# A change to a kernel

A Trainium2 kernel in raw Bass. Each change is traced through the code before it is run; then its result is given, and at the end why.

## The kernel

This version passes the check below. Parts that the changes do not touch are left out, as marked.

~~~python
from contextlib import ExitStack
import concourse.bass as bass
from concourse import mybir
ACT = mybir.ActivationFunctionType
ALU = mybir.AluOpType
AX = mybir.AxisListType
F32 = mybir.dt.float32
I32 = mybir.dt.int32
U32 = mybir.dt.uint32
def build_recommender(
    nc, user_dense, user_id, item_id, item_category, item_dur_bkt, item_dense, history_seq,
    user_W, item_W, cat_W, dur_W, hist_W, aW0, ab0, aW1, ab1, aW2, ab2,
    mW0, mb0, mW1, mb1, mW2, mb2, out,
):
    P = 128
    BATCH, HISTORY = history_seq.shape
    TILES = BATCH // P
    D = hist_W.shape[1]
    LAST = hist_W.shape[0] - 1
    LAST_KEY = float(-LAST)
    A0, A1 = aW0.shape[1], aW1.shape[1]
    UNIT = 8
    SLOTS = 2
    HALF = UNIT // 2
    N = HALF * P
    BLOCK = SLOTS * UNIT
    BLOCKS = -(-HISTORY // BLOCK)
    COLS = BLOCKS * BLOCK
    HEAD = 4
    LEAST = (HEAD - 1) * BLOCK
    WHOLE = HEAD - 2
    PARTIAL_START = WHOLE * BLOCK
    PARTIAL_UNITS = (HEAD - WHOLE) * SLOTS
    PARTIAL_COLUMNS = PARTIAL_UNITS * UNIT
    REST_START = HEAD * BLOCK
    C_DIM, DUR_DIM = cat_W.shape[1], dur_W.shape[1]
# ... lines 37 to 43 stand in the diff
    X_HI = D + DENSE
    CD_AT = -(-X_HI // 32) * 32
    CD = C_DIM + DUR_DIM
    X_K = CD_AT + CD
    ACT_COUNTS = 3
    AHEAD = 2
    CAT_CHUNKS = -(-cat_W.shape[0] // P)
    CHUNKS = CAT_CHUNKS + 1
# ... lines 52 to 54 left out
    UNITS = HEAD * SLOTS
# ... lines 56 to 62 left out
    with ctx:
        def sb(name, shape, dt=F32):
            return ctx.enter_context(nc.sbuf_tensor(name, shape, dt))
        def bank(name):
            return ctx.enter_context(nc.psum_tensor(name, [P, N], F32))
        def sem(name):
            return ctx.enter_context(nc.semaphore(name))
        def slot_sems(name):
            return [sem(f"{name}_{s}") for s in range(SLOTS)]
        ids = sb("ids", [P, 4, TILES], I32)
# ... lines 73 to 79 stand in the diff
        unsorted = sb("unsorted", [P, HISTORY])
        top = sb("top", [P, SLOTS, UNIT])
        keys_sorted = sb("keys_sorted", [P, TILES + 2, COLS])
        index_head = sb("index_head", [P, HEAD, BLOCK], U32)
        index_rest = sb("index_rest", [P, BLOCK], U32)
        index_rest_sorted = sb("index_rest_sorted", [P, 2, COLS - REST_START], U32)
# ... lines 86 to 94 stand in the diff
        tile_starts = sb("tile_starts", [P, TILES + AHEAD + 1])
        order_keys = sb("order_keys", [P, TILES])
# ... lines 97 to 100 left out
        rank = sb("rank", [P, TILES])
        rank_in = sb("rank_in", [P, TILES + AHEAD + 1, TILES])
# ... lines 103 to 109 stand in the diff
        back_values = sb("back_values", [P, TILES, TILES])
        back_below = sb("back_below", [P, TILES])
        own_most = sb("own_most", [1, TILES], I32)
        needed = sb("needed", [1, TILES + 3], I32)
# ... lines 114 to 141 left out
        last_score = sb("last_score", [P, TILES])
# ... lines 143 to 149 left out
        fixed = sb("fixed", [P, BLOCK], I32)
        fixed_scores = sb("fixed_scores", [P, BLOCK])
        neg_max = sb("neg_max", [P, 1])
        weighted = sb("weighted", [P, D + 1, E_COLS])
# ... lines 154 to 160 stand in the diff
        row_numbers = sb("row_numbers", [P, CAT_CHUNKS])
        cd_rows = sb("cd_rows", [P, CHUNKS, CD])
        ids_diagonal = sb("ids_diagonal", [P, 2, P])
        one_hot = sb("one_hot", [P, CHUNKS, P])
        xT_hi = sb("xT_hi", [X_K, (TILES + AHEAD) * P])
# ... lines 166 to 168 left out
        neg_mbias2 = sb("neg_mbias2", [P, 1])
# ... lines 170 to 172 left out
        hist_flat = hist[:, :, :, :].rearrange("p u c d -> p (u c d)")
        signs = hist_flat[:, 0:TILES * HISTORY].rearrange("p (t c) -> p t c", t=TILES)
# ... lines 175 to 181 stand in the diff
        p_xT = [p_misc[:, 0:P], p_misc[:, P:2 * P]]
# ... lines 183 to 192 stand in the diff
        history_loaded = sem("history_loaded")
        attention_weights_loaded = sem("attention_weights_loaded")
# ... lines 195 to 200 left out
        numbers_step = sem("numbers_step")
# ... lines 202 to 206 left out
        beaten_summed = sem("beaten_summed")
# ... lines 208 to 219 stand in the diff
        places_ready = sem("places_ready")
        last_scores_ready = sem("last_scores_ready")
        fold_step = sem("fold_step")
        cleared = sem("cleared")
# ... lines 224 to 233 left out
        landed = [slot_sems(f"landed_{v}") for v in range(HEAD)]
        landed_rest = [slot_sems(f"landed_rest_{b}") for b in range(2)]
        rest_pooled = sem("rest_pooled")
# ... lines 237 to 242 stand in the diff
        pool_passed = sem("pool_passed")
# ... lines 244 to 252 left out
        scored = slot_sems("scored")
        last_step = sem("last_step")
        sort_step = sem("sort_step")
        dve_passed = sem("dve_passed")
        block_sorted = sem("block_sorted")
# ... lines 258 to 265 left out
        x_taken = sem("x_taken")
# ... lines 267 to 273 left out
        cd_copied = sem("cd_copied")
# ... lines 275 to 281 left out
        z_ready = sem("z_ready")
# ... lines 283 to 380 left out
        def _(pool):
# ... lines 382 to 385 left out
            nc.gpsimd.affine_select(out=identity[:, :], in_=identity[:, :], compare_op=ALU.not_equal, fill=1.0,
                                    base=0, pattern=[[-1, P]], channel_multiplier=1).then_inc(identity_step, 1)
            nc.gpsimd.memset(cd_rows[:, :, :], 0.0)
# ... lines 389 to 397 stand in the diff
            for t in range(TILES):
                pool.indirect_dma_start(
                    features[:, t, F_USER:F_USER + D], None, user_W,
                    bass.IndirectOffsetOnAxis(ap=ids_clamped[:, 1, t:t + 1], axis=0),
                ).then_inc(users_landed, 16)
            pool.wait_ge(ids_step, 2)
            for t in range(TILES):
                pool.indirect_dma_start(
# ... lines 406 to 416 stand in the diff
                        hist[:, unit, k, :], None, hist_W,
                        bass.IndirectOffsetOnAxis(ap=index[:, k:k + 1], axis=0),
                    ).then_inc(semaphore, 16)
            rest_count = pool.alloc_register("pool_rest_count")
# ... lines 421 to 438 stand in the diff
                    v, s = WHOLE + u // SLOTS, u % SLOTS
                    if start % BLOCK == 0:
                        pool.wait_ge(index_ready[v], t + 1)
                        pool.sem_inc(pool_passed, 1)
# ... lines 443 to 447 left out
                with pool.If(columns > PARTIAL_START):
                    pool.wait_ge(partial_pooled, t + 1)
                    pool.sem_inc(pool_passed, 1)
                    gather_columns(0)
                    with pool.If(columns > REST_START):
                        with pool.Fori(0, REST_PAIRS) as pair:
                            for b in range(2):
                                with pool.If(columns > pair * (2 * BLOCK) + (HEAD + b) * BLOCK):
# ... lines 456 to 458 left out
                                    pool.sem_inc(pool_passed, 1)
                                    for s in range(SLOTS):
# ... lines 461 to 471 stand in the diff
                act.dma_start(ids[:, n, :], per_row(table_ids)).then_inc(ids_loaded, 16)
# ... lines 473 to 483 stand in the diff
                last = nc.scalar.activation(wins[:, 1, j, :], p_order[1][:, :], ACT.Sign, bias=order_bias[:, j:j + 1],
# ... lines 485 to 490 stand in the diff
            act.wait_ge(last_l0, 1)
# ... lines 492 to 496 left out
            nc.scalar.activation(neg_mbias2[:, :], mbias2[:, :], ACT.Copy, scale=-1.0).then_inc(sigmoid_step, 1)
            act.wait_ge(needed_ready, 1)
            base = act.alloc_register("act_blocks")
# ... lines 500 to 513 left out
            def act_unit(g, s):
                act.wait_ge(layer0_done[s], g)
                act.wait_ge(transposed[s], g + 1)
                nc.scalar.activation(histT[:, s, :], p_T[:, :], ACT.Copy).then_inc(copied[s], 1)
# ... lines 518 to 522 left out
            def take_x(u, taken, first):
                if not first:
                    act.wait_ge(small_taken, taken)
# ... lines 526 to 534 stand in the diff
                    ins = nc.scalar.activation(ids_diagonal[:, n, :], identity[:, :], ACT.Copy, scale=small(place))
                ins.then_inc(diagonals_ready, 1)
            def copy_xT(u):
# ... lines 538 to 541 left out
                nc.scalar.activation(xT_hi[0:X_HI, at], p_xT[1][0:X_HI, :], ACT.Copy).then_inc(xT_copied, 1)
            def copy_cd(u):
# ... lines 544 to 546 left out
                nc.scalar.activation(xT_hi[CD_AT:X_K, at], p_cd, ACT.Copy).then_inc(cd_copied, 1)
            def copy_pool(t):
                act.wait_ge(pool_transposed, t + 2)
                nc.scalar.activation(poolT[:, :], p_poolT, ACT.Copy).then_inc(pool_copied, 1)
# ... lines 551 to 566 left out
            def prepare_xT(t):
                copy_pool(t)
                with act.If(t < TILES - AHEAD):
                    copy_xT(t + AHEAD)
# ... lines 571 to 616 left out
        def _(pe):
# ... lines 618 to 621 left out
            for h in range(2):
                for k in range(HALF):
                    j = h * HALF + k
# ... lines 625 to 639 stand in the diff
                    last = nc.tensor.transpose(p_items[c][0:D, k * P:(k + 1) * P], features[:, c * HALF + k, 0:D], identity[:, :])
                last.then_inc(items_transposed, 1)
            pe.wait_ge(fold_step, 4)
            pe.wait_ge(itemT_copied, 2)
            for h in range(2):
                last = nc.tensor.matmul(p_h1[h * A0:(h + 1) * A0, 0:1], w_hist[0:D, 0:A0], last_column[:, :],
                                        start=True, stop=True)
            last.then_inc(last_bias_summed, 1)
            pe.wait_ge(fold_step, 5)
            for h in range(2):
                last = nc.tensor.matmul(p_h0[h * A0:(h + 1) * A0, :], w_last[:, :], natural_itemT[:, h * N:(h + 1) * N],
                                        start=True, stop=True)
            last.then_inc(last_l0, 1)
# ... lines 653 to 658 stand in the diff
            last.then_inc(last_l2, 1)
            pe.wait_ge(last_scored, 1)
            pe.wait_ge(mlp_loaded, MLP_LOADS)
            pe.wait_ge(needed_ready, 1)
            base = pe.alloc_register("pe_blocks")
# ... lines 664 to 669 left out
            def layer2(s, g):
                pe.wait_ge(scored[s], g)
                pe.wait_ge(relu1_done[s], g + 1)
                for k in range(HALF):
                    last = nc.tensor.matmul(p_score[:, s * UNIT + 2 * k:s * UNIT + 2 * k + 2],
                                            h1[:, s, k * P:(k + 1) * P], w2[:, :], start=True, stop=True)
# ... lines 676 to 682 stand in the diff
                    last = nc.tensor.transpose(p_T[:, k * P:(k + 1) * P],
                                               hist[:, unit, 2 * k:2 * k + 2, :].rearrange("p c d -> p (c d)"), identity[:, :])
                last.then_inc(transposed[s], 1)
                layer1(1 - s, g)
                pe.wait_ge(relu0_done[1 - s], g + s)
                pe.sem_inc(pe_passed, 1)
# ... lines 689 to 705 stand in the diff
                pe.wait_ge(diagonals_ready, u + 1)
                pe.sem_inc(pe_passed, 1)
                nc.tensor.transpose(p_xT[0], x_now[:, 0:2 * D], identity[:, :])
                nc.tensor.transpose(p_xT[1][0:X_HI, :], x_now[:, 2 * D:2 * D + X_HI], identity[:, :])
                for n in range(2):
                    last = nc.tensor.matmul(p_ids[:, n * P:(n + 1) * P], ones[:, :], ids_diagonal[:, n, :],
                                            start=True, stop=True)
                last.then_inc(x_transposed, 1)
            def sum_cd(u):
                pe.wait_ge(one_hot_ready, u + 1)
                pe.sem_inc(pe_passed, 1)
                for c in range(CHUNKS):
                    last = nc.tensor.matmul(p_cd, cd_rows[:, c, :], one_hot[:, c, :], start=(c == 0), stop=(c == CHUNKS - 1))
                last.then_inc(cd_summed, 1)
# ... lines 720 to 726 left out
            def transpose_pool(t):
                pe.wait_ge(z_ready, t + 1)
# ... lines 729 to 731 left out
            def sum_m0(t):
                pe.wait_ge(pool_copied, t + 1)
                for m in range(M0 // P):
                    last = nc.tensor.matmul(p_m0[:, m * P:(m + 1) * P], mw0_pool[:, m * P:(m + 1) * P], poolT[:, :],
                                            start=False, stop=m == M0 // P - 1)
                last.then_inc(m0_summed, 1)
            def sum_m1(t):
                pe.wait_ge(m0_ready, t + 1)
                for m in range(M0 // P):
                    last = nc.tensor.matmul(p_m1, mw1[:, m, :], m0[:, m, :], start=(m == 0), stop=(m == M0 // P - 1))
                last.then_inc(m1_summed, 1)
# ... lines 743 to 757 stand in the diff
            def prepare_cd(t):
                with pe.If(t < TILES - AHEAD):
                    sum_cd(t + AHEAD)
                sum_m1(t)
# ... lines 762 to 776 stand in the diff
            transpose_x(1)
            pe.wait_ge(cd_copied, 1)
            sum_cd(1)
            start_m0(0)
            with pe.Fori(0, TILES) as t:
                columns = columns_of(pe, t + 1)
                before = pe.snap(base, min_val=1, max_val=TILES * BLOCKS + 1)
# ... lines 784 to 790 stand in the diff
                for s in range(SLOTS):
                    pe_unit(t, before + 1, s, WHOLE * SLOTS + s, rows_ready[s], t + 1)
                    steps[1, s](t)
# ... lines 794 to 825 left out
        def _(dve):
# ... lines 827 to 834 left out
            nc.vector.memset(last_row[:, D:], 1.0).then_inc(cleared, 1)
            nc.vector.memset(w_hist[:, :], 0.0).then_inc(weights_cleared, 1)
            nc.vector.memset(w_product[:, :], 0.0).then_inc(weights_cleared, 1)
            def clamp_ids(tables, step):
                for n, table, _ in tables:
                    last = nc.vector.tensor_scalar(ids_f[:, n, :], ids[:, n, :], 0.0, float(table.shape[0]), ALU.is_lt, ALU.mult)
                last.then_inc(clamp_step, 1)
                dve.wait_ge(clamp_step, step + 1)
                for n, table, _ in tables:
                    last = nc.vector.tensor_tensor(ids_f[:, n, :], ids_f[:, n, :], ids[:, n, :], ALU.add)
                last.then_inc(clamp_step, 1)
                dve.wait_ge(clamp_step, step + 2)
                for n, table, destination in tables:
                    last = nc.vector.tensor_scalar(destination, ids_f[:, n, :], 0.0, float(table.shape[0] - 1), ALU.max, ALU.min)
                return last
            dve.wait_ge(user_ids_loaded, 16)
# ... lines 851 to 861 stand in the diff
            dve.wait_ge(history_loaded, 16)
            for t in range(ACT_COUNTS, TILES):
                last = nc.vector.tensor_scalar(signs[:, t, :], history[:, t, :], float(LAST), 0.0, ALU.is_lt, ALU.add,
                                               accum_out=counts[:, t:t + 1])
            last.then_inc(counts_step, 1)
            dve.wait_ge(signs_summed, 1)
# ... lines 868 to 874 stand in the diff
            dve.wait_ge(ids_loaded, 16 * 3)
            clamp_ids([(2, cat_W, features[:, :, F_SMALL + CATEGORY]), (3, dur_W, features[:, :, F_SMALL + DURATION]),
                       (0, item_W, ids_clamped[:, 0, :])], 2).then_inc(ids_step, 1)
            dve.wait_ge(order_transposed[0], 1)
            for j in range(TILES):
                last = nc.vector.tensor_scalar(wins[:, 0, j, :], p_order[0][:, :], order_keys[:, j:j + 1], 0.0, ALU.is_gt, ALU.add,
                                               accum_out=beaten[:, j:j + 1])
            last.then_inc(rank_step, 1)
            dve.wait_ge(rank_step, 1)
            dve.wait_ge(beaten_summed, 1)
            nc.vector.scalar_tensor_tensor(out=rank[:, :], in0=beaten_signs[:, :], scalar=0.5, in1=beaten[:, :],
                                           op0=ALU.mult, op1=ALU.add).then_inc(rank_step, 1)
            dve.wait_ge(rank_step, 2)
            tile_by_place = [P, TILES + AHEAD + 1, TILES]
            nc.vector.tensor_tensor(rank_in[:, :, :], rank[:, :].unsqueeze(1).broadcast_to(tile_by_place),
# ... lines 890 to 932 stand in the diff
                nc.vector.tensor_copy(last_count[:, slot], last_sum[:, :])
                nc.vector.tensor_scalar(no_last[:, :], last_sum[:, :], 0.5, NO_MAX, ALU.is_lt, ALU.mult)
                nc.vector.scalar_tensor_tensor(out=with_last[:, :], in0=last_sum[:, :], scalar=0.5, in1=row_scores[:, slot],
                                               op0=ALU.is_gt, op1=ALU.mult).then_inc(last_step, 1)
                dve.wait_ge(last_step, u * 3 + 2)
                dve.sem_inc(dve_passed, 1)
                nc.vector.tensor_tensor(max_start[:, slot], with_last[:, :], no_last[:, :], ALU.add).then_inc(last_step, 1)
                dve.wait_ge(last_step, u * 3 + 3)
                dve.sem_inc(dve_passed, 1)
            def take_small(u):
# ... lines 943 to 950 stand in the diff
                                        ALU.is_equal).then_inc(small_taken, 1)
                dve.wait_ge(small_taken, u + 1)
                dve.sem_inc(dve_passed, 1)
            def mark_ids(u):
# ... lines 955 to 957 left out
                dve.sem_inc(dve_passed, 1)
                nc.vector.tensor_tensor(one_hot[:, 0:CAT_CHUNKS, :], p_ids[:, 0:P].unsqueeze(1).broadcast_to([P, CAT_CHUNKS, P]),
                                        row_numbers[:, :].unsqueeze(2).broadcast_to([P, CAT_CHUNKS, P]), ALU.is_equal)
                nc.vector.tensor_tensor(one_hot[:, CAT_CHUNKS, :], p_ids[:, P:2 * P], row_numbers[:, 0:1].broadcast_to([P, P]),
                                        ALU.is_equal).then_inc(one_hot_ready, 1)
            def mark_rows(u):
                slot = slice(u, u + 1) if isinstance(u, int) else bass.ds(u, 1)
                dve.wait_ge(features_summed, u)
                dve.sem_inc(dve_passed, 1)
                nc.vector.tensor_copy(p_rank.unsqueeze(1), rank_in[:, slot, :]).then_inc(rank_passed, 1)
                dve.wait_ge(rank_passed, u - (AHEAD - 1))
                dve.sem_inc(dve_passed, 1)
# ... lines 970 to 976 stand in the diff
                    dve.sem_inc(dve_passed, 1)
# ... lines 978 to 999 stand in the diff
                nc.vector.tensor_tensor(corner, corner, wd[h * D:(h + 1) * D, :], ALU.add).then_inc(fold_step, 1)
            for h in range(2):
                nc.vector.tensor_tensor(w_item[:, h * A0:(h + 1) * A0], wb[:, :], wd[0:D, :],
                                        ALU.subtract).then_inc(fold_step, 1)
            dve.wait_ge(fold_step, 4)
            nc.vector.scalar_tensor_tensor(out=w_last[:, :], in0=w_product[0:D, 0:A0], scalar=last_column[:, :],
                                           in1=w_item[:, 0:A0], op0=ALU.mult, op1=ALU.add).then_inc(fold_step, 1)
# ... lines 1007 to 1013 left out
            nc.vector.tensor_tensor(b_last[:, :], p_h1[:, 0:1], b0[:, :], ALU.add).then_inc(fold_step, 1)
# ... lines 1015 to 1044 left out
            FLASH_STEPS = 4
# ... lines 1046 to 1093 left out
            def finish_tile(t):
# ... lines 1095 to 1097 left out
                dve.sem_inc(dve_passed, 1)
                nc.vector.tensor_scalar(x_pool[:, :], pooled[:, 0:D], inv_sum[:, :], None, ALU.mult).then_inc(history_pooled, 1)
            def dve_unit(t, g, s, between):
                dve.wait_ge(copied[s], g + 1)
                nc.vector.tensor_tensor(
                    productT[:, s, :].rearrange("p (k b) -> p k b", k=HALF), p_T[:, :].rearrange("p (k b) -> p k b", k=HALF),
                    itemT[:, bass.ds(t * P, P)].unsqueeze(1).broadcast_to([2 * D, HALF, P]), ALU.mult).then_inc(product_ready[s], 1)
# ... lines 1105 to 1108 left out
            with dve.Fori(0, TILES) as t:
                columns, columns_next = (dve.snap(register, min_val=0, max_val=HISTORY) for register in columns_at)
                before = dve.snap(base, min_val=1, max_val=(TILES - 1) * BLOCKS + 1)
                sorted_before = dve.snap(before + blocks_of(columns))
# ... lines 1113 to 1119 stand in the diff
                    with dve.If(t < TILES - 1):
                        index_head_block(t + 1, 0, sorted_before)
                        sort_block(t + 1, 1, sorted_before + 1)
# ... lines 1123 to 1246 left out
~~~

## The check

Each version is built for the chip and then run in the instruction-level simulator with its race detector on. The run must end, and the outputs must be finite and agree with the reference within bounds. A version can fail by a data race, a semaphore race, a deadlock, NaN or inf, wrong values, a read of memory that it has not written, or a refusal by the build. The simulator fills memory that was never written with NaN and refuses most reads of bytes that still belong to an earlier tile.

## Change 1, to the kernel above

~~~diff
--- before.py
+++ after.py
@@ -37,7 +37,7 @@
     UD, ID = user_dense.shape[1], item_dense.shape[1]
     DENSE = UD + ID
     F_USER, F_DENSE, F_SMALL = D, 2 * D, 2 * D + DENSE
-    SMALL = ("category", "duration", "last_score", "row", "partition", "place")
+    SMALL = ("category", "duration", "last_score", "partition", "place")
     F_DIM = F_SMALL + len(SMALL)
     X_SMALL = F_SMALL + D
     M0, M1 = mW0.shape[1], mW1.shape[1]
@@ -73,7 +73,9 @@
         ids_f = sb("ids_f", [P, 4, TILES])
         ids_clamped = sb("ids_clamped", [P, 2, TILES], U32)
         history = sb("history", [P, TILES, HISTORY], I32)
-        record = sb("record", [P, HISTORY], I32)
+        record = sb("record", [P, TILES + AHEAD, HISTORY])
+        wraps = sb("wraps", [P, HISTORY])
+        is_zero = sb("is_zero", [P, HISTORY])
         wrapped = sb("wrapped", [P, HISTORY])
         is_rest = sb("is_rest", [P, HISTORY])
         last_sum = sb("last_sum", [P, 1])
@@ -86,9 +88,9 @@
         sign_bias = sb("sign_bias", [P, 1])
         sign_sums = sb("sign_sums", [P, ACT_COUNTS])
         counts = sb("counts", [P, TILES])
-        numbers_i = sb("numbers_i", [P, 4, TILES], I32)
-        numbers = sb("numbers", [P, 4, TILES])
-        places, row_numbers_here, partitions_here = numbers[:, 0, :], numbers[:, 1, :], numbers[:, 2, 0:1]
+        numbers_i = sb("numbers_i", [P, 3, TILES], I32)
+        numbers = sb("numbers", [P, 3, TILES])
+        places, rows_below = numbers[:, 0, :], numbers[:, 2, :]
         across_i = sb("across_i", [P, P], I32)
         across = sb("across", [P, P])
         tile_starts_i = sb("tile_starts_i", [P, TILES + AHEAD + 1], I32)
@@ -103,7 +105,6 @@
         first_rows = sb("first_rows", [P, TILES, TILES])
         first_counts = sb("first_counts", [P, TILES])
         row_one_hot = sb("row_one_hot", [P, 2, TILES, P])
-        record_rows = sb("record_rows", [P, AHEAD], U32)
         row_scores = sb("row_scores", [P, TILES + AHEAD])
         back_rows = sb("back_rows", [P, TILES + AHEAD, P])
         back_places = sb("back_places", [P, TILES + AHEAD, TILES])
@@ -154,7 +155,7 @@
         pooled = sb("pooled", [P, D + 1])
         inv_sum = sb("inv_sum", [P, 1])
         x_pool = sb("x_pool", [P, D])
-        features = sb("features", [P, TILES, F_DIM])
+        features = sb("features", [P, TILES, F_DIM + HISTORY])
         x_now = sb("x_now", [P, X_SMALL + len(SMALL)])
         ones = sb("ones", [P, P])
         row_numbers_i = sb("row_numbers_i", [P, CAT_CHUNKS], I32)
@@ -175,7 +176,7 @@
         natural_itemT = histT[0:D, :, :].rearrange("d s n -> d (s n)")
         def small(n):
             return x_now[:, X_SMALL + n:X_SMALL + n + 1]
-        CATEGORY, DURATION, LAST_SCORE, ROW, PARTITION, PLACE = range(len(SMALL))
+        CATEGORY, DURATION, LAST_SCORE, PARTITION, PLACE = range(len(SMALL))
         p_T, p_h0, p_h1 = bank("p_T"), bank("p_h0"), bank("p_h1")
         p_score, p_e = bank("p_score"), bank("p_e")
         p_misc, p_misc2, p_m0 = bank("p_misc"), bank("p_misc2"), bank("p_m0")
@@ -183,10 +184,10 @@
         p_ids = p_misc[:, 2 * P:4 * P]
         p_poolT, p_m1 = p_misc2[0:D, 0:P], p_misc2[:, P:2 * P]
         p_cd, p_z = p_misc2[CD_AT:CD_AT + CD, 0:P], p_misc2[:, 2 * P:2 * P + 1]
-        p_features = p_misc2[:, 2 * P + 32:2 * P + 32 + F_DIM]
+        p_features = p_score[:, SLOTS * UNIT:SLOTS * UNIT + F_DIM + HISTORY]
         p_rank = p_e[:, N - TILES:N]
         p_order = [p_h0, p_h1]
-        p_row = [p_misc[:, 0:1], p_misc2[:, 0:1]]
+        p_records = [p_features[:, F_DIM:], p_e[:, 0:HISTORY]]
         p_items = [p_T, p_h0]
         user_ids_loaded = sem("user_ids_loaded")
         ids_loaded = sem("ids_loaded")
@@ -208,12 +209,13 @@
         rank_step = sem("rank_step")
         rank_passed = sem("rank_passed")
         row_marked = sem("row_marked")
-        row_found = sem("row_found")
-        row_ready = sem("row_ready")
+        first_marked = sem("first_marked")
+        history_copied = sem("history_copied")
+        records_summed = sem("records_summed")
+        needed_summed = sem("needed_summed")
         needed_ready = sem("needed_ready")
         first_summed = sem("first_summed")
-        record_landed = sem("record_landed")
-        record_taken = sem("record_taken")
+        record_copied = sem("record_copied")
         keys_made = sem("keys_made")
         items_landed = sem("items_landed")
         users_landed = sem("users_landed")
@@ -237,6 +239,7 @@
         block_pooled = [sem(f"block_pooled_{v}") for v in range(WHOLE)]
         partial_pooled = sem("partial_pooled")
         index_ready = [sem(f"index_ready_{v}") for v in range(HEAD)]
+        index_first_ready = sem("index_first_ready")
         rest_index_ready = sem("rest_index_ready")
         rows_ready = [sem(f"rows_ready_{u}") for u in range(PARTIAL_UNITS)]
         pe_passed = sem("pe_passed")
@@ -389,9 +392,8 @@
             nc.gpsimd.memset(mw0_hi[:, :], 0.0).then_inc(mlp_cleared, 1)
             nc.gpsimd.iota(row_numbers_i[:, :], pattern=[[P, CAT_CHUNKS]], base=0, channel_multiplier=1).then_inc(numbers_step, 1)
             nc.gpsimd.iota(numbers_i[:, 0, :], pattern=[[1, TILES]], base=0, channel_multiplier=0).then_inc(numbers_step, 1)
-            nc.gpsimd.iota(numbers_i[:, 1, :], pattern=[[1, TILES]], base=0, channel_multiplier=TILES).then_inc(numbers_step, 1)
-            nc.gpsimd.iota(numbers_i[:, 2, :], pattern=[[0, TILES]], base=0, channel_multiplier=1).then_inc(numbers_step, 1)
-            nc.gpsimd.iota(numbers_i[:, 3, :], pattern=[[-1, TILES]], base=BATCH - 1, channel_multiplier=-TILES).then_inc(numbers_step, 1)
+            nc.gpsimd.iota(numbers_i[:, 1, :], pattern=[[0, TILES]], base=0, channel_multiplier=1).then_inc(numbers_step, 1)
+            nc.gpsimd.iota(numbers_i[:, 2, :], pattern=[[-1, TILES]], base=BATCH - 1, channel_multiplier=-TILES).then_inc(numbers_step, 1)
             nc.gpsimd.iota(across_i[:, :], pattern=[[1, P]], base=0, channel_multiplier=0).then_inc(numbers_step, 1)
             nc.gpsimd.iota(tile_starts_i[:, :], pattern=[[P, TILES + AHEAD + 1]], base=-(N // 2), channel_multiplier=0).then_inc(numbers_step, 1)
             pool.wait_ge(ids_step, 1)
@@ -406,11 +408,6 @@
                     features[:, t, 0:D], None, item_W,
                     bass.IndirectOffsetOnAxis(ap=ids_clamped[:, 0, t:t + 1], axis=0),
                 ).then_inc(items_landed, 16)
-            def gather_record(slot):
-                pool.indirect_dma_start(
-                    record[:, :], None, history_seq,
-                    bass.IndirectOffsetOnAxis(ap=record_rows[:, slot:slot + 1], axis=0),
-                ).then_inc(record_landed, 16)
             def gather(unit, columns, index, semaphore):
                 for k in columns:
                     pool.indirect_dma_start(
@@ -421,18 +418,13 @@
             pool.reg_mov(rest_count, 0)
             pool.wait_ge(hist_cleared, 1)
             pool.wait_ge(needed_ready, 1)
-            pool.wait_ge(row_ready, 1)
-            gather_record(0)
-            pool.wait_ge(row_ready, 2)
-            pool.wait_ge(record_taken, 1)
-            gather_record(1)
             with pool.Fori(0, TILES) as t:
                 columns = own_columns_of(pool, t)
                 def gather_whole(v):
-                    pool.wait_ge(index_ready[v], t + 1)
                     pool.wait_ge(block_pooled[v], t + 1)
-                    pool.sem_inc(pool_passed, 1)
                     for s in range(SLOTS):
+                        pool.wait_ge(index_first_ready if (v, s) == (0, 0) else index_ready[v], t + 1)
+                        pool.sem_inc(pool_passed, 1)
                         gather(v * SLOTS + s, range(UNIT), index_head[:, v, s * UNIT:(s + 1) * UNIT], landed[v][s])
                 def gather_columns(start):
                     u, k = divmod(start, UNIT)
@@ -461,11 +453,6 @@
                                         gather(UNITS + b * SLOTS + s, range(UNIT), index_rest[:, s * UNIT:(s + 1) * UNIT],
                                                landed_rest[b][s])
                 gather_whole(1)
-                with pool.If(t < TILES - AHEAD):
-                    pool.wait_ge(row_ready, t + (AHEAD + 1))
-                    pool.wait_ge(record_taken, t + AHEAD)
-                    pool.sem_inc(pool_passed, 1)
-                    gather_record(0)
         @block.scalar
         def _(act):
             for n, table_ids in ((0, item_id), (2, item_category), (3, item_dur_bkt)):
@@ -473,11 +460,13 @@
             for counted in (*copied, *relu0_done, *relu1_done, *scored, z_ready):
                 act.sem_inc(counted, 1)
             act.wait_ge(cleared, 1)
+            nc.scalar.activation(neg_mbias2[:, :], sign_bias[:, :], ACT.Sign)
             act.wait_ge(history_loaded, 16)
             for t in range(ACT_COUNTS):
                 last = nc.scalar.activation(signs[:, t, :], history[:, t, :], ACT.Sign, scale=-1.0, bias=sign_bias[:, :],
                                             accum_out=sign_sums[:, t:t + 1])
             last.then_inc(signs_summed, 1)
+            nc.scalar.activation(features[:, :, F_DIM:], history[:, :, :], ACT.Copy, scale=-1.0).then_inc(history_copied, 1)
             act.wait_ge(order_ready, 2)
             act.wait_ge(order_transposed[1], 1)
             for j in range(TILES):
@@ -485,6 +474,8 @@
                                             accum_out=beaten_signs[:, j:j + 1])
             last.then_inc(beaten_summed, 1)
             act.wait_ge(beaten_summed, 1)
+            act.wait_ge(records_summed, 2)
+            nc.scalar.activation(record[:, 1, :], p_records[1], ACT.Copy).then_inc(record_copied, 1)
             act.wait_ge(attention_weights_loaded, ATTENTION_LOADS)
             act.wait_ge(items_transposed, 2)
             nc.scalar.activation(natural_itemT[:, N:2 * N], p_items[1][0:D, :], ACT.Copy).then_inc(itemT_copied, 1)
@@ -526,9 +517,11 @@
                     act.wait_ge(x_transposed, taken)
                 act.wait_ge(features_summed, taken + 1)
                 act.sem_inc(act_passed, 1)
+                if not isinstance(u, int):
+                    nc.scalar.activation(record[:, bass.ds(u, 1), :], p_features[:, F_DIM:].unsqueeze(1), ACT.Copy).then_inc(record_copied, 1)
                 nc.scalar.activation(x_now[:, 0:2 * D].rearrange("p (n d) -> p n d", n=2),
                                      p_features[:, 0:D].unsqueeze(1).broadcast_to([P, 2, D]), ACT.Copy)
-                nc.scalar.activation(x_now[:, 2 * D:], p_features[:, D:], ACT.Copy).then_inc(x_taken, 1)
+                nc.scalar.activation(x_now[:, 2 * D:], p_features[:, D:F_DIM], ACT.Copy).then_inc(x_taken, 1)
                 act.wait_ge(x_taken, taken + 1)
                 act.sem_inc(act_passed, 1)
                 for n, place in enumerate((CATEGORY, DURATION)):
@@ -625,15 +618,19 @@
                     last = nc.tensor.transpose(p_order[h][:, k * P:(k + 1) * P],
                                                order_keys[:, j:j + 1].broadcast_to([P, P]), identity[:, :])
                 last.then_inc(order_transposed[h], 1)
-            pe.wait_ge(places_ready, 1)
+            pe.wait_ge(history_copied, 1)
             for slot in range(AHEAD):
-                pe.wait_ge(row_marked, slot + 1)
                 for j in range(TILES):
-                    last = nc.tensor.matmul(p_row[slot], row_one_hot[:, slot, j, :], features[:, j, F_SMALL + ROW:F_SMALL + ROW + 1],
+                    if slot == 0 and j == 0:
+                        pe.wait_ge(first_marked, 1)
+                    elif j == (HALF if slot == 0 else 0):
+                        pe.wait_ge(row_marked, slot + 1)
+                    last = nc.tensor.matmul(p_records[slot], row_one_hot[:, slot, j, :], features[:, j, F_DIM:],
                                             start=j == 0, stop=j == TILES - 1)
-                last.then_inc(row_found, 1)
-            pe.wait_ge(first_summed, 1)
-            nc.tensor.matmul(p_m0[0:1, 0:TILES], ones[:, 0:1], first_counts[:, :], start=True, stop=True).then_inc(row_found, 1)
+                last.then_inc(records_summed, 1)
+                if slot == 0:
+                    pe.wait_ge(first_summed, 1)
+                    nc.tensor.matmul(p_m0[0:1, 0:TILES], ones[:, 0:1], first_counts[:, :], start=True, stop=True).then_inc(needed_summed, 1)
             pe.wait_ge(items_landed, 16 * TILES)
             for c in range(2):
                 for k in range(HALF):
@@ -653,6 +650,7 @@
             pe.wait_ge(last_relu0, 1)
             nc.tensor.matmul(p_h1[0:2 * A1, :], w1[:, :], h0[:, 1, :], start=True, stop=True).then_inc(last_l1, 1)
             pe.wait_ge(last_relu1, 1)
+            pe.wait_ge(keys_made, 4)
             for k in range(HALF):
                 last = nc.tensor.matmul(p_score[:, k:UNIT:HALF], h1[:, 1, k * P:(k + 1) * P], w2[:, :],
                                         start=True, stop=True)
@@ -676,7 +674,7 @@
                 last.then_inc(layer2_done[s], 1)
             late_blocks = pe.alloc_register("pe_late_blocks")
             pe.reg_mov(late_blocks, 0)
-            def pe_unit(t, g, s, unit, rows_landed, count):
+            def pe_unit(t, g, s, unit, rows_landed, count, scores_free=None):
                 pe.wait_ge(product_ready[1 - s], g + s)
                 pe.wait_ge(rows_landed, count)
                 for k in range(HALF):
@@ -689,17 +687,19 @@
                 nc.tensor.matmul(p_h0[:, :].rearrange("p (k b) -> p k b", k=HALF), w_item[:, :],
                                  itemT[0:D, bass.ds(t * P, P)].unsqueeze(1).broadcast_to([D, HALF, P]),
                                  start=True, stop=False)
+                if scores_free is not None:
+                    scores_free()
                 layer2(1 - s, g)
                 pe.wait_ge(copied[s], g + 1)
                 nc.tensor.matmul(p_h0[:, :], w_hist[:, :], histT[:, s, :], start=False, stop=False)
                 pe.wait_ge(product_ready[s], g + 1)
                 nc.tensor.matmul(p_h0[:, :], w_product[:, :], productT[:, s, :],
                                  start=False, stop=True).then_inc(layer0_done[s], 1)
-            def sum_features(u, taken, slot):
+            def sum_features(u, taken, slot, width):
                 pe.wait_ge(row_marked, taken + 1)
                 pe.sem_inc(pe_passed, 1)
                 for j in range(TILES):
-                    last = nc.tensor.matmul(p_features, row_one_hot[:, slot, j, :], features[:, j, :],
+                    last = nc.tensor.matmul(p_features[:, 0:width], row_one_hot[:, slot, j, :], features[:, j, 0:width],
                                             start=j == 0, stop=j == TILES - 1)
                 last.then_inc(features_summed, 1)
             def transpose_x(u):
@@ -743,15 +743,15 @@
             def sum_m2(t):
                 pe.wait_ge(m1_ready, t + 1)
                 nc.tensor.matmul(p_z, m1[:, :], mw2[:, :], start=True, stop=True).then_inc(m2_summed, 1)
-            def prepare_features(t):
+            def prepare_features(t, g):
                 with pe.If(t < TILES - AHEAD):
-                    pe.wait_ge(z_ready, t + 1)
-                    pe.wait_ge(cd_copied, t + AHEAD)
-                    sum_features(t + AHEAD, t + AHEAD, 0)
-            def prepare_xT(t):
+                    pe.wait_ge(scored[1], g + 1)
+                    sum_features(t + AHEAD, t + AHEAD, 0, F_DIM + HISTORY)
+            def take_scores_back(t):
                 with pe.If(t < TILES - AHEAD):
                     pe.wait_ge(x_taken, t + (AHEAD + 1))
                     pe.sem_inc(pe_passed, 1)
+            def prepare_xT(t):
                 transpose_pool(t)
                 with pe.If(t < TILES - AHEAD):
                     transpose_x(t + AHEAD)
@@ -762,15 +762,14 @@
             def begin_m0(t):
                 sum_m2(t)
                 start_m0(t)
-            steps = {(0, 0): prepare_features, (0, 1): prepare_xT, (1, 0): sum_m0, (1, 1): prepare_cd, (2, 0): begin_m0}
+            steps = {(0, 1): prepare_xT, (1, 0): sum_m0, (1, 1): prepare_cd, (2, 0): begin_m0}
             pe.wait_ge(users_landed, 16 * TILES)
             pe.wait_ge(last_scores_ready, 1)
-            pe.wait_ge(row_ready, AHEAD)
             pe.wait_ge(needed_ready, 1)
-            sum_features(0, 0, 0)
+            sum_features(0, 0, 0, F_DIM)
             transpose_x(0)
             pe.wait_ge(x_taken, 1)
-            sum_features(1, 1, 1)
+            sum_features(1, 1, 1, F_DIM)
             pe.wait_ge(x_taken, 2)
             sum_cd(0)
             pe.wait_ge(xT_copied, 1)
@@ -784,7 +783,10 @@
                 whole = pe.snap(t * (16 * UNIT) + 16 * UNIT)
                 def whole_block(g, v, n):
                     for s in range(SLOTS):
-                        pe_unit(t, g, s, v * SLOTS + s, landed[v][s], whole)
+                        pe_unit(t, g, s, v * SLOTS + s, landed[v][s], whole,
+                                (lambda: take_scores_back(t)) if (n, s) == (0, 1) else None)
+                        if (n, s) == (0, 0):
+                            prepare_features(t, g)
                         if (n, s) in steps:
                             steps[n, s](t)
                 whole_block(before, 0, 0)
@@ -851,11 +853,11 @@
             clamp_ids([(1, user_W, ids_clamped[:, 1, :])], 0).then_inc(ids_step, 1)
             nc.vector.memset(needed[:, 0:TILES + 1], 0)
             nc.vector.memset(needed[:, TILES + 1:TILES + 3], LEAST)
-            dve.wait_ge(numbers_step, 7)
+            dve.wait_ge(numbers_step, 6)
             nc.vector.tensor_copy(row_numbers[:, :], row_numbers_i[:, :])
             nc.vector.tensor_copy(across[:, :], across_i[:, :])
             nc.vector.tensor_copy(tile_starts[:, :], tile_starts_i[:, :])
-            for n, place in ((0, PLACE), (1, ROW), (2, PARTITION)):
+            for n, place in ((0, PLACE), (1, PARTITION)):
                 nc.vector.tensor_copy(features[:, :, F_SMALL + place], numbers_i[:, n, :])
             nc.vector.tensor_copy(numbers[:, :, :], numbers_i[:, :, :]).then_inc(places_ready, 1)
             nc.vector.memset(hist_flat[:, TILES * HISTORY:UNITS * UNIT * D], 0.0).then_inc(hist_cleared, 1)
@@ -868,7 +870,7 @@
             nc.vector.tensor_scalar(counts[:, 0:ACT_COUNTS], sign_sums[:, :], 0.5, 0.5 * HISTORY, ALU.mult, ALU.add).then_inc(counts_step, 1)
             dve.wait_ge(counts_step, 2)
             dve.wait_ge(places_ready, 1)
-            nc.vector.scalar_tensor_tensor(out=order_keys[:, :], in0=counts[:, :], scalar=float(BATCH), in1=numbers[:, 3, :],
+            nc.vector.scalar_tensor_tensor(out=order_keys[:, :], in0=counts[:, :], scalar=float(BATCH), in1=rows_below,
                                            op0=ALU.mult, op1=ALU.add).then_inc(order_ready, 1)
             dve.wait_ge(order_ready, 1)
             nc.vector.tensor_scalar(order_bias[:, :], order_keys[:, :], -1.0, -0.5, ALU.mult, ALU.add).then_inc(order_ready, 1)
@@ -890,43 +892,42 @@
                                     tile_starts[:, :].unsqueeze(2).broadcast_to(tile_by_place), ALU.subtract).then_inc(rank_step, 1)
             dve.wait_ge(rank_step, 3)
             place_by_row = [P, TILES, P]
-            for slot in range(AHEAD):
-                nc.vector.tensor_tensor(row_one_hot[:, slot, :, :], across[:, :].unsqueeze(1).broadcast_to(place_by_row),
-                                        rank_in[:, slot, :].unsqueeze(2).broadcast_to(place_by_row),
-                                        ALU.is_equal).then_inc(row_marked, 1)
+            def mark_places(slot, places_here, marked):
+                half = [P, places_here.stop - places_here.start, P]
+                nc.vector.tensor_tensor(row_one_hot[:, slot, places_here, :], across[:, :].unsqueeze(1).broadcast_to(half),
+                                        rank_in[:, slot, places_here].unsqueeze(2).broadcast_to(half),
+                                        ALU.is_equal).then_inc(marked, 1)
+            mark_places(0, slice(0, HALF), first_marked)
+            mark_places(0, slice(HALF, TILES), row_marked)
             nc.vector.scalar_tensor_tensor(out=first_rows[:, :, :], in0=rank_in[:, 0:TILES, :], scalar=0.0,
                                            in1=counts[:, :].unsqueeze(1).broadcast_to([P, TILES, TILES]),
                                            op0=ALU.is_equal, op1=ALU.mult).then_inc(rank_step, 1)
             dve.wait_ge(rank_step, 4)
             nc.vector.tensor_reduce(first_counts[:, :], first_rows[:, :, :], op=ALU.add, axis=AX.X).then_inc(first_summed, 1)
-            for slot in range(AHEAD):
-                dve.wait_ge(row_found, slot + 1)
-                nc.vector.tensor_copy(record_rows[:, slot:slot + 1], p_row[slot]).then_inc(row_ready, 1)
-            dve.wait_ge(row_found, AHEAD + 1)
-            nc.vector.tensor_copy(own_most[:, :], p_m0[0:1, 0:TILES])
-            nc.vector.tensor_scalar(needed[:, 1:TILES + 1], p_m0[0:1, 0:TILES], float(LEAST), None, ALU.max).then_inc(needed_ready, 1)
-            dve.wait_ge(needed_ready, 1)
-            nc.vector.memset(xT_hi[X_HI // 32 * 32:CD_AT, :], 0.0).then_inc(cleared, 1)
+            mark_places(1, slice(0, TILES), row_marked)
+            def put_needed():
+                dve.wait_ge(needed_summed, 1)
+                nc.vector.tensor_copy(own_most[:, :], p_m0[0:1, 0:TILES])
+                nc.vector.tensor_scalar(needed[:, 1:TILES + 1], p_m0[0:1, 0:TILES], float(LEAST), None, ALU.max).then_inc(needed_ready, 1)
             KEY_STEPS = 4
-            def make_keys(u):
-                dve.wait_ge(record_landed, u * 16 + 16)
-                dve.sem_inc(dve_passed, 1)
-                nc.vector.tensor_scalar(wrapped[:, :], record[:, :], 0.0, float(LAST + 1), ALU.is_lt, ALU.mult).then_inc(keys_made, 1)
+            def make_keys(u, negated, between=None):
+                nc.vector.tensor_scalar(wraps[:, :], negated, 0.0, -float(LAST + 1), ALU.is_gt, ALU.mult).then_inc(keys_made, 1)
+                nc.vector.tensor_scalar(is_zero[:, :], negated, 0.0, None, ALU.is_equal).then_inc(keys_made, 1)
+                if between is not None:
+                    between()
                 dve.wait_ge(keys_made, u * KEY_STEPS + 1)
                 dve.sem_inc(dve_passed, 1)
-                nc.vector.tensor_tensor(wrapped[:, :], wrapped[:, :], record[:, :], ALU.add).then_inc(keys_made, 1)
-                dve.wait_ge(keys_made, u * KEY_STEPS + 2)
-                dve.sem_inc(dve_passed, 1)
-                nc.vector.tensor_scalar(wrapped[:, :], wrapped[:, :], 0.0, float(LAST), ALU.max, ALU.min).then_inc(keys_made, 1)
+                nc.vector.scalar_tensor_tensor(out=wrapped[:, :], in0=negated, scalar=LAST_KEY, in1=wraps[:, :],
+                                               op0=ALU.max, op1=ALU.add).then_inc(keys_made, 1)
                 dve.wait_ge(keys_made, u * KEY_STEPS + 3)
                 dve.sem_inc(dve_passed, 1)
-                nc.vector.scalar_tensor_tensor(out=unsorted[:, :], in0=record[:, :], scalar=0.0, in1=wrapped[:, :],
-                                               op0=ALU.is_equal, op1=ALU.subtract).then_inc(keys_made, 1)
+                nc.vector.scalar_tensor_tensor(out=unsorted[:, :], in0=wrapped[:, :], scalar=0.0, in1=is_zero[:, :],
+                                               op0=ALU.min, op1=ALU.add).then_inc(keys_made, 1)
                 dve.wait_ge(keys_made, u * KEY_STEPS + 4)
-                dve.sem_inc(record_taken, 1)
+                dve.sem_inc(dve_passed, 1)
             def make_start(u):
                 slot = slice(u, u + 1) if isinstance(u, int) else bass.ds(u, 1)
-                nc.vector.tensor_scalar(is_rest[:, :], wrapped[:, :], float(LAST), 0.0, ALU.is_ge, ALU.add,
+                nc.vector.tensor_scalar(is_rest[:, :], wrapped[:, :], LAST_KEY, 0.0, ALU.is_le, ALU.add,
                                         accum_out=last_sum[:, :]).then_inc(last_step, 1)
                 dve.wait_ge(last_step, u * 3 + 1)
                 dve.sem_inc(dve_passed, 1)
@@ -943,8 +944,6 @@
                 slot = slice(u, u + 1) if isinstance(u, int) else bass.ds(u, 1)
                 dve.wait_ge(x_taken, u + 1)
                 dve.sem_inc(dve_passed, 1)
-                if not isinstance(u, int):
-                    nc.vector.tensor_copy(record_rows[:, 0:1], small(ROW)).then_inc(row_ready, 1)
                 nc.vector.tensor_copy(row_scores[:, slot], small(LAST_SCORE))
                 nc.vector.tensor_scalar(back_rows[:, slot, :], across[:, :].unsqueeze(1), small(PARTITION), None, ALU.is_equal)
                 nc.vector.tensor_scalar(back_places[:, slot, :], places.unsqueeze(1), small(PLACE), None,
@@ -970,7 +969,7 @@
                 nc.vector.tensor_tensor(row_one_hot[:, 0, :, :], across[:, :].unsqueeze(1).broadcast_to(place_by_row),
                                         p_rank.unsqueeze(2).broadcast_to(place_by_row), ALU.is_equal).then_inc(row_marked, 1)
             found = top[:, :, :].rearrange("p s c -> p (s c)")
-            def sort_block(t, v, sorted_before):
+            def sort_block(t, v, sorted_before, first_found=None):
                 dve.wait_ge(block_sorted, sorted_before)
                 for s in range(SLOTS):
                     dve.wait_ge(sort_step, sorted_before * 4 + 2 * s)
@@ -978,22 +977,33 @@
                     nc.vector.max(out=top[:, s, :], in_=unsorted[:, :]).then_inc(sort_step, 1)
                     dve.wait_ge(sort_step, sorted_before * 4 + 2 * s + 1)
                     dve.sem_inc(dve_passed, 1)
+                    if s == 0 and first_found is not None:
+                        first_found()
                     nc.vector.match_replace(out=unsorted[:, :], in_to_replace=top[:, s, :], in_values=unsorted[:, :],
                                             imm_value=LAST_KEY).then_inc(sort_step, 1)
                 kept = nc.vector.tensor_copy(keys_sorted[:, bass.ds(t + 1, 1), bass.ds(v * BLOCK, BLOCK)], found.unsqueeze(1))
                 if isinstance(v, int):
                     kept.then_inc(block_sorted, 1)
+            def index_keys(destination, keys, done):
+                nc.vector.tensor_scalar(destination, keys, -1.0, 0.0, ALU.mult, ALU.max).then_inc(done, 1)
             def index_head_block(t, v, sorted_before):
                 dve.wait_ge(block_sorted, sorted_before + 1)
                 dve.sem_inc(dve_passed, 1)
-                nc.vector.tensor_scalar(index_head[:, v, :].unsqueeze(1), keys_sorted[:, bass.ds(t + 1, 1), v * BLOCK:(v + 1) * BLOCK],
-                                        -1.0, 0.0, ALU.mult, ALU.max).then_inc(index_ready[v], 1)
+                if v == 0:
+                    index_keys(index_head[:, v, 0:UNIT].unsqueeze(1), keys_sorted[:, bass.ds(t + 1, 1), 0:UNIT], index_first_ready)
+                    index_keys(index_head[:, v, UNIT:].unsqueeze(1), keys_sorted[:, bass.ds(t + 1, 1), UNIT:BLOCK], index_ready[v])
+                else:
+                    index_keys(index_head[:, v, :].unsqueeze(1), keys_sorted[:, bass.ds(t + 1, 1), v * BLOCK:(v + 1) * BLOCK], index_ready[v])
             def index_rest_block(t, v):
                 nc.vector.tensor_scalar(index_rest_sorted[:, bass.ds(t & 1, 1), bass.ds((v - HEAD) * BLOCK, BLOCK)]
                                         .rearrange("p a c -> p (a c)"), found, -1.0, 0.0, ALU.mult, ALU.max).then_inc(block_sorted, 1)
-            make_keys(0)
-            sort_block(0, 0, 1)
-            index_head_block(0, 0, 1)
+            dve.wait_ge(records_summed, 1)
+            make_keys(0, p_records[0], put_needed)
+            sort_block(0, 0, 1, lambda: index_keys(index_head[:, 0, 0:UNIT], top[:, 0, :], index_first_ready))
+            dve.wait_ge(index_first_ready, 1)
+            dve.wait_ge(block_sorted, 2)
+            index_keys(index_head[:, 0, UNIT:].unsqueeze(1), keys_sorted[:, 1:2, UNIT:BLOCK], index_ready[0])
+            nc.vector.memset(xT_hi[X_HI // 32 * 32:CD_AT, :], 0.0).then_inc(cleared, 1)
             dve.wait_ge(attention_weights_loaded, ATTENTION_LOADS)
             for h in range(2):
                 corner = w_hist[h * D:(h + 1) * D, h * A0:(h + 1) * A0]
@@ -1113,7 +1123,8 @@
                 def begin_next():
                     with dve.If(t < TILES - 1):
                         dve.wait_ge(sort_step, sorted_before * 4)
-                        make_keys(t + 1)
+                        dve.wait_ge(record_copied, t + 1)
+                        make_keys(t + 1, record[:, bass.ds(t + 1, 1), :].rearrange("p a c -> p (a c)"))
                         make_start(t + 1)
                         sort_block(t + 1, 0, sorted_before)
                 def sort_second():
~~~

### Trace

1. Hunks in order.
- SMALL loses "row": F_DIM drops by one, and so do the tail indices of x_now.
- record becomes fp32 [P, TILES+AHEAD, HISTORY]; wraps and is_zero are new.
- numbers_i and numbers shrink to 3 planes; record_rows goes.
- features widens by HISTORY columns.
- p_features moves from p_misc2 to p_score, column 16 on; p_records lies in p_score and p_e.
- Semaphores: row_found, row_ready, record_landed and record_taken go; first_marked, history_copied, records_summed, needed_summed, record_copied and index_first_ready come.
- Pool: one iota fewer, record gathers gone, per-slot index waits.
- ACT: dummy Sign into neg_mbias2, negated history copy, record copies.
- PE: record sums, keys_made wait, scores_free hook, width argument, changed waits in prepare_features.
- DVE: half marks, new key arithmetic, put_needed inside make_keys, split index block, later xT_hi memset.

2. Shapes. The order transposes fill h*HALF+k for h in 0..1, so TILES is 8 with HALF=4. x_now[:, 2*D:] has F_SMALL+D+5-2D = D+DENSE+5 columns, and p_features[:, D:F_DIM] has 2D+DENSE+5-D, the same. p_features ends at column 16+F_DIM+HISTORY of 512. The values of HISTORY and DENSE are not printed. `signs` inside hist_flat only bounds HISTORY, so this fit stays an assumption. SBUF grows by tens of bytes per history column; no total can be formed.

3. Iotas. Increments on numbers_step are row_numbers_i, three numbers_i planes, across_i and tile_starts_i: six. The wait is 6. rows_below is plane 2, the old plane 3. PARTITION reads plane 1, which has channel_multiplier 1. Closed.

4. First records. ACT writes features[:, :, F_DIM:] = -history and increments history_copied; PE waits for 1. With slot 0, j=0 waits first_marked 1, j=4 waits row_marked 1. With slot 1, j=0 waits row_marked 2. DVE gives first_marked 1, row_marked 1, first_summed, then row_marked 2 by mark_places(1, ...), all before its wait on records_summed. PE needs first_summed between the two slots, and it is already issued. No cycle. ACT issues the history copy before its order waits, so no cycle there either.

5. Does the removed places_ready wait on PE expose anything? The first record matmuls read only row_one_hot and the history columns. DVE itself waits places_ready before the order keys, so row_marked follows it. Closed.

6. Key arithmetic with n=-h. h=0: wraps 0, wrapped 0, is_zero 1, unsorted 1; the old form gave 1-0. h=5: -5. h=LAST+3: max gives -LAST. h=-1: n=1, wraps -(LAST+1), wrapped -LAST; the old clamp gave LAST. h=-(LAST+4): wrapped is +3, min gives 0; the old clamp gave 0. is_rest compares wrapped <= LAST_KEY, equal to the old is_ge LAST. Only `negated` is in PSUM, so each instruction has at most one PSUM input, as the Trainium skill's PSUM page asks.

7. keys_made goes 1 (wraps), 2 (is_zero), then the wait for 1; third op after it; the wait for 3 covers is_zero and wrapped; the wait for 4 ends it. For u=7 the values are 29 to 32. The Vector queue is strict FIFO by the PSUM page, and each wait names the last producer needed. put_needed waits needed_summed, which PE raises without needing any keys. Closed.

8. The removed `dve.wait_ge(needed_ready, 1)`: can DVE load registers from needed too early? DVE next waits keys_made 3, raised by an op issued after both writes, on a FIFO engine. Ordered before any later load.

9. PSUM reuse in the prelude. p_records[0] is read by the first three key ops; PE writes p_score next at the last layer2, after `pe.wait_ge(keys_made, 4)`. p_records[1] is read by ACT before its itemT copy, and PE waits itemT_copied 2 before going on. p_m0 is read before needed_ready, which PE waits for. The dummy write to neg_mbias2 precedes ACT's own beaten_summed wait, so the real write follows it.

10. record_copied: the prelude raises 1 for slot 1. In the loop u=t+2: u=2 gives 2, u=7 gives 7. DVE at t=0 waits 1 and reads record 1; t=1 waits 2 and reads record 2; t=6 waits 7 and reads record 7. Each slot is written once, so no overwrite hazard. PE's loop sum has width F_DIM+HISTORY, so the copied columns are fresh.

11. Index split. Tile 0: sort_step 5 is waited before `first_found`, so top[:, 0, :] is complete. index_first_ready 1, then the rest after block_sorted 2 gives index_ready[0] 1. Tile t+1 raises both to t+2. Pool at t waits t+1 on index_first_ready for v=0, s=0 and on index_ready[v] otherwise. Match. top is next rewritten only after a block_sorted wait, later than the index read.

12. p_score in the loop. At g=1, s=0: PE issues layer2(1, 1), finishes the unit, then waits scored[1] >= 2. scored starts at 1, and that layer2 earns the second increment. Scores of half 0 came earlier through the same consumer. The feature sum then has the bank alone. At s=1, take_scores_back waits x_taken >= t+3 before layer2(0, g); take_x(0) and (1) took it to 2, and u=2 gives 3 at t=0. At t=5, u=7 gives 8. At t=6 and 7 both Ifs are skipped. Accumulation: the sum opens and closes with no other matmul in the bank between, so no bits are cleared mid-group.

13. Could that wait deadlock? PE stops in unit s=1 after transposed[1] and layer1(0, g), with layer2(0, g) withheld. ACT must reach take_x before it needs layer2_done[0] of this block, and must score half 1 before take_x. take_x directly after act_unit(g, 0) satisfies both. After act_unit(g, 1) it might hang. The lines fixing this order (518 to 522, 571 to 616) are left out, so nothing printed shows a cycle.

14. Removed waits z_ready and cd_copied in prepare_features. They guarded p_misc2, where p_features no longer lies. transpose_pool still waits z_ready t+1. It follows x_taken t+3, raised by ACT in take_x(t+2), which likely comes after copy_cd(t+1). Closed as far as printed.

15. The xT_hi memset moved after the first index block. It still increments cleared, and ACT's printed wait is for 1, met by the sign_bias memset. DVE reaches the memset without waiting for cleared.

16. Weighing. Values, counts and first reads all agree. The riskiest access is the loop's feature sum in p_score beside the scores, held by `pe.wait_ge(scored[1], g + 1)` and by take_scores_back's x_taken wait. The remaining danger is a hang from ACT's unseen order. The forecast is a pass.

Verdict before the run: it passes the check (chance of passing: 72 in 100).

### Result

The version passed the check. It also gave the right result on a Trainium2 chip.

## Why change 1 passed

A near version failed with a data race:

~~~text
RaceCondition: Single-core race (core 0)
READ(index_head) without proper synchronization with prior op WRITE(index_head) which is DVE instruction #87, but this READ is only synchronized with DVE instructions through #86.
Prior Instruction I-2121 : DVE TensorScalarPtr out=[dt.uint32@index_head_set+40:[[64, 128], [1, 8]]] in=[dt.float32@keys_sorted_set+248:[[2080, 128], [1, 8]], -1, 0] op0=AluOpType.mult reverse0=False op1=AluOpType.max reverse1=False apply_transpose=False is_tensor_scalar_addr=False is_scalar_tensor_tensor=False is_tensor_tensor_scan=False negate_second_output=False  update:S[index_ready_2]++1
[cut]
~~~

From that version to this one:

~~~diff
--- before.py
+++ after.py
@@ -990,8 +990,9 @@
                 dve.wait_ge(block_sorted, sorted_before + 1)
                 dve.sem_inc(dve_passed, 1)
-                for s in range(SLOTS):
-                    index_keys(index_head[:, v, s * UNIT:(s + 1) * UNIT].unsqueeze(1),
-                               keys_sorted[:, bass.ds(t + 1, 1), v * BLOCK + s * UNIT:v * BLOCK + (s + 1) * UNIT],
-                               index_first_ready if (v, s) == (0, 0) else index_ready[v])
+                if v == 0:
+                    index_keys(index_head[:, v, 0:UNIT].unsqueeze(1), keys_sorted[:, bass.ds(t + 1, 1), 0:UNIT], index_first_ready)
+                    index_keys(index_head[:, v, UNIT:].unsqueeze(1), keys_sorted[:, bass.ds(t + 1, 1), UNIT:BLOCK], index_ready[v])
+                else:
+                    index_keys(index_head[:, v, :].unsqueeze(1), keys_sorted[:, bass.ds(t + 1, 1), v * BLOCK:(v + 1) * BLOCK], index_ready[v])
             def index_rest_block(t, v):
                 nc.vector.tensor_scalar(index_rest_sorted[:, bass.ds(t & 1, 1), bass.ds((v - HEAD) * BLOCK, BLOCK)]
~~~

The place most easily broken is the split of index publication into halves. Pool waits for `index_ready[v]` at `t + 1`, a count that assumes one increment per block and tile. For v = 0 this version gives the first half its own semaphore, `index_first_ready`, and only the second half raises `index_ready[0]`. For every other v one `index_keys` call writes all 16 indices and raises `index_ready[v]` once. Tile 0 follows the same count.

The near version wrote both halves of every block separately, and for v >= 1 both raised `index_ready[v]`. After the first half the count already met `t + 1`. The message names the unsynchronized write: `index_head_set+40`, 8 elements, is 2 * 16 + 8, block 2's second half, updating `index_ready_2`. The read was synchronized only through DVE #86, one short of #87. The message does not name the reader; likely it is a Pool gather in `gather_columns`, which waits once per block with `pool.wait_ge(index_ready[v], t + 1)`.

The deciding rule, that the count a reader waits for must not be met before the last write it needs, comes from the code and the message. From tile 1 the surplus count would be satisfied even earlier; that is not run.

The trace in hindsight. The forecast was right. Step 11 decided it: both semaphores go to `t + 2` for tile t+1 and Pool waits `t + 1`. It counted block 0 but did not count the single increment for v >= 1, where the near version failed. One statement is false: step 8 says DVE next waits `keys_made` 3, but after `put_needed` it first waits for 1, which was raised by an op issued earlier. The wait for 3 follows before any later load, so that step's conclusion stands. Step 13 left ACT's order open and step 14 leaned on that order; both rested on left-out lines; step 2's bank fit rested on sizes that are not printed. The pass settles that this build fits and has no hang on the paths that this run took; the chip run gave the right result too. The message's row of 2080 keys is 10 * 208, so `COLS` is 208 and `HISTORY` at most that; `DENSE` stays unprinted.

To carry over. When one write that raises a semaphore is split into several, recount for every block index how many increments each tile gives, and check that the consumer's `t + 1` can be met only by the last write it needs.
